# A change to a kernel

A Trainium2 kernel in raw Bass. Each change is traced through the code before it is run; then its result is given, and at the end why.

## The inputs

From the reference program:

~~~python
kernel_name = 'mk_gps_d1_gnn_r32_2ffeb4'
~~~

The reference program's inputs, by name, type and shape:

~~~text
x: float32 [512, 1024]
src: int32 [8192]
dst: int32 [8192]
L0_gnn_W_hh: float32 [2048, 1024]
L0_gnn_b_hh: float32 [1024]
L0_gnn_W_oo: float32 [2048, 1024]
L0_gnn_b_oo: float32 [1024]
L0_gnn_W_ho: float32 [2048, 1024]
L0_gnn_b_ho: float32 [1024]
L0_gnn_W_a: float32 [1024, 1]
L0_gnn_b_a: float32 [1]
L0_gnn_W_hn: float32 [2048, 1024]
L0_gnn_b_hn: float32 [1024]
L0_gnn_W_on: float32 [2048, 1024]
L0_gnn_b_on: float32 [1024]
L0_mix_w_qkv: float32 [1024, 3072]
L0_mix_b_qkv: float32 [3072]
L0_mix_w_proj: float32 [1024, 1024]
L0_mix_b_proj: float32 [1024]
L0_ffn_ln1_g: float32 [1024]
L0_ffn_ln1_b: float32 [1024]
L0_ffn_w1: float32 [128, 1024]
L0_ffn_b1: float32 [128]
L0_ffn_ln2_g: float32 [128]
L0_ffn_ln2_b: float32 [128]
L0_ffn_w2: float32 [1024, 128]
L0_ffn_b2: float32 [1024]
~~~

## The kernel

This version passes the check below. Parts that the changes do not touch are left out, as marked.

~~~python
import numpy as np
import concourse.bass as bass
from concourse import mybir
F32 = mybir.dt.float32
F32R = mybir.dt.float32r
BF16 = mybir.dt.bfloat16
FP16 = mybir.dt.float16
I32 = mybir.dt.int32
U32 = mybir.dt.uint32
ALU = mybir.AluOpType
ACT = mybir.ActivationFunctionType
AX = mybir.AxisListType
RMAX = bass.bass_isa.ReduceOp.max
RADD = bass.bass_isa.ReduceOp.add
P = 128
N = 512
D = 1024
H = 128
HEADS = 16
HD = D // HEADS
MT = N // P
KT = D // P
CW = 512
HALF = KT * CW // 2
E = 8192
ET = E // P
E_HH, E_OO = 256, 1280
T_HO = (E - E_HH - E_OO) // P
T_OO = E_OO // P
T_RAW = T_HO + T_OO
# ... lines 31 to 36 left out
LN_EPS = 1e-5
ROUND = 12582912.0
# ... lines 39 to 45 left out
BIASED = sorted(BIAS_ROW)
# ... lines 47 to 63 left out
T_EARLY = 36
SLOTS = 8
LAG = 2
SECOND = 2
LOADED = 4
# ... lines 69 to 76 stand in the diff
DEN8 = {(Q1, 0, 2): 0, (HN0, 1, 0): 1}
KV_AT = {(K1, 0, 0): 0, (Q0, 0, 0): 1}
def build(nc, x, src, dst, wt, bias_rows, bq, w_a, b_a, ln1_g, ln1_b, w1, b1, ln2_g, ln2_b, w2, b2, out):
    xn_d = nc.dram_tensor("xn_scratch", (MT, P, D), F32, kind="Internal").ap()
    table_d = nc.dram_tensor("edge_tables", (2 * 2 * N, D), F32, kind="Internal").ap()
    table_tiles = table_d.rearrange("(b m p) d -> b m p d", m=MT, p=P)
    top_d = nc.dram_tensor("node_top", (MT, P, D), F32, kind="Internal").ap()
    mix_d = nc.dram_tensor("mix_out", (MT, P, D), F32, kind="Internal").ap()
# ... lines 85 to 90 left out
    def sb(name, shape, dt, at=None):
        size = int(np.prod(shape[1:])) * mybir.dt.size(dt)
        return nc.alloc_sbuf_tensor_at(name, shape, dt, offset=region(size) if at is None else at)
# ... lines 94 to 103 left out
    w1_raw = sb("w1_raw", [P, D], F32, at_b)
    w2_raw = sb("w2_raw", [P, KT, H], F32, at_b + 4096)
    wq_tmp = sb("wq_tmp", [P, D], F32, at_b + 8192)
    feat_raw = sb("feat_raw", [P, 2, 2, D], F32, at_b)
    feat_dst_hi = sb("feat_dst_hi", [P, KT, E_HH], F32R, at_b)
    feat_dst_lo = sb("feat_dst_lo", [P, KT, E_HH], F32R, at_b + 8192)
    kbuf = sb("kbuf", [P, MT, CW], F32, at_b)
    vbuf = sb("vbuf", [P, MT, 4, P + 1], F32, at_b + 8192)
    qT1 = sb("qT1", [P, 4, N], F32, at_b)
    xn_raw = sb("xn_raw", [P, MT, D], F32, at_b)
    top = sb("top", [P, MT, D], F32, at_b)
    q8 = [sb(f"q8_{m}", [P, D], BF16, at_b + 4096 * m) for m in range(MT)]
    q8T = [sb(f"q8T_{m}", [P, KT, P], BF16, at_b + 4096 * m + 2048) for m in range(MT)]
    at_edge = region(4096 + 2048)
    wa_bc = sb("wa_bc", [P, D], F32, at_edge)
# ... lines 119 to 129 left out
    rows = sb("gathered_rows", [P, SLOTS, D], F32, at_big)
    dst_rows = sb("gathered_dst", [P, SECOND, D], F32, at_big + SLOTS * 4096)
# ... lines 132 to 138 left out
    x2 = sb("x2", [P, MT, D], F32, at_big)
    hbuf = sb("hbuf", [P, MT, D], F32, at_big + 16384)
# ... lines 141 to 162 left out
    g1_bc = sb("g1_bc", [P, D], F32, at_q)
    bb1_bc = sb("bb1_bc", [P, D], F32, at_q + 4096)
# ... lines 165 to 167 left out
    at_kv = region(8192)
    feat_src_lo = sb("feat_src_lo", [P, KT, E_HH], F32R, at_kv)
    tmp = sb("tmp", [P, 2, N], F32, at_kv)
    before16 = sb("before16", [P, P], FP16, at_kv)
    ones16 = sb("ones16", [P, P], FP16, at_kv + 256)
# ... lines 173 to 179 stand in the diff
    at_braw = region(2048)
    sel8 = sb("sel8", [P, 4, P], F32R, at_braw)
    q2 = [sb(f"q2_{m}", [P, H], BF16, at_braw + 512 * m) for m in range(MT)]
    q2T = [sb(f"q2T_{m}", [P, P], BF16, at_braw + 512 * m + 256) for m in range(MT)]
    at_bhl = region(4096)
    bias_bc = sb("bias_bc", [P, CW], F32, at_bhl)
# ... lines 186 to 189 left out
    iota = sb("iota", [P, N], FP16)
    ks8 = sb("ks8", [P, KT * 8], F32)
    rz = sb("rz", [P, N], F32, at_run + 2048)[64:72, :]
    z0 = sb("z0", [P, KT, P], F32, at_bhl)
# ... lines 194 to 196 left out
    zeros = sb("zeros", [P, P], FP16)
    w1T = sb("w1T", [P, KT, H], BF16)
    w2T = sb("w2T", [P, D], BF16)
    src_i = sb("src_i", [P, ET], I32)
    dst_i = sb("dst_i", [P, ET], I32)
    src_f = sb("src_f", [P, UT], F32)
    dst_f = sb("dst_f", [P, UT], F32)
    src_row = sb("src_row", [P, T_GATHERED], I32)
    dst_row = sb("dst_row", [P, T_GATHERED], I32)
    block_i = sb("block_i", [P, T_GATHERED], I32)
# ... lines 207 to 210 left out
    mx_e = sb("max_of_edge", [P, UT], F32)
    ex = sb("ex", [P, UT], F32)
    ex16 = sb("ex16", [P, UT], FP16)
    ex_hi = sb("ex_hi", [P, UT], F32)
    ex_lo = sb("ex_lo", [P, UT], F32)
# ... lines 216 to 222 stand in the diff
    wsum = sb("wsum", [P, 2], F32)
    wtot = sb("wtot", [P, 2], F32)
    wmean = sb("wmean", [P, 2], F32)
    wscale = sb("wscale", [P, 2], F32)
    wback = sb("wback", [P, 2], F32)
    mv2 = sb("mv2", [P, MT, 2], F32)
    bank_low = nc.alloc_psum_tensor("bank_low", [P, NB, CW], F32)
    bank_high = nc.alloc_psum_tensor("bank_high", [P, NB, CW], F32)
    bank = [t[:, i, :] for t in (bank_low, bank_high) for i in range(NB)]
    def sem(name):
        return nc.alloc_semaphore(name)
# ... lines 234 to 298 left out
    A_lo_done = sem("A_lo_done")
# ... lines 300 to 302 left out
    z0_done = sem("z0_done")
    bhn1_loaded = sem("bhn1_loaded")
    xnr_loaded = sem("xnr_loaded")
    xn_hi_done = sem("xn_hi_done")
    xn_lo_done = sem("xn_lo_done")
# ... lines 308 to 318 stand in the diff
    y_psum = sem("y_psum")
    y_read = sem("y_read")
    gelu_done = sem("gelu_done")
    q2_ready = sem("q2_ready")
    q2T_psum = sem("q2T_psum")
# ... lines 324 to 331 left out
    xT, feat_src, feat_dst = ([[t[:, k, :] for k in range(KT)] for t in pair]
                              for pair in ((xT_hi, xT_lo), (feat_src_hi, feat_src_lo), (feat_dst_hi, feat_dst_lo)))
    oT = [[t[:, :] for t in half] for half in (oT_hi, oT_lo)]
    one_up = iota[:, 1:P + 1]
# ... lines 336 to 346 left out
    def use_of(kind, a, j):
        return USES.index((kind, a, j))
# ... lines 349 to 383 left out
    def _(sp):
        def load_x(m):
            sp.dma_start(x_in[:, m, :], x[m]).then_inc(x_loaded[m], 16)
        def load_half(c, h):
            sp.dma_start(raw[:, h, :], wt[WEIGHTS[c], :, h * HALF:(h + 1) * HALF]).then_inc(raw_loaded[h], 16)
        def load_bias(c):
            if c in BIASED:
                sp.wait_ge(seeded, seeds_to(c)) if seeds_to(c) else None
                sp.dma_start(bias_bc[:, :], bias_rows[BIAS_ROW[c], 0].partition_broadcast(P)).then_inc(bias_loaded, 16)
        def store(slot, dram, ready):
            sp.wait_ge(*ready)
            sp.dma_start(dram, stage[:, slot, :]).then_inc(stage_stored[slot], 16)
        def load_x_part(c):
            col = 0 if c == PR0 else CW
            if c == PR0:
                sp.wait_ge(oT_lo_done, KT)
            else:
                sp.wait_ge(x_added, MT)
            for m in range(MT):
                sp.dma_start(x_part[:, m, :], x[m, :, col:col + CW]).then_inc(x_part_loaded, 16)
# ... lines 404 to 409 left out
        sp.dma_start(w1_raw[:, :], w1).then_inc(w12_loaded, 16)
        sp.dma_start(w2_raw[:, :, :], w2).then_inc(w12_loaded, 16)
        for h in range(2):
            sp.wait_ge(w_lo_done, h + 1)
            load_half(1, h)
        for m in range(MT):
            sp.wait_ge(xn_ready, m + 1)
            sp.dma_start(xn_d[m], xn[:, m, :]).then_inc(xn_stored, 16)
        def load_next(c, h):
            sp.wait_ge(w_lo_done, 2 * (c - 1) + h + 1)
            load_half(c, h)
        for c in range(TABLES):
            load_next(c + 2, 0)
            load_bias(c + 1)
            for m in range(MT):
                store(m % 2, table_tiles[2 * (c // 4) + 1 - c % 4 // 2, m, :, (c % 2) * CW:(c % 2 + 1) * CW], was_read(c, m))
            load_next(c + 2, 1)
        for c in range(TABLES, BON0):
# ... lines 428 to 432 left out
            if c == HN1:
                sp.wait_ge(prod_ready, FIRST[HN1] + HEAD)
                for m in range(MT):
                    sp.dma_start(xn_raw[:, m, :], xn_d[m]).then_inc(xnr_loaded, 16)
            if c in STORED:
                dram = mix_d if c in (PR0, PR1) else top_d
                col = 0 if c in (HN0, ON0, PR0) else CW
                for i, m in enumerate(ROWS[c]):
                    store((stored_no(c) + i) % 2, dram[m, :, col:col + CW], was_read(c, i))
# ... lines 442 to 446 left out
        for s in range(2):
            sp.wait_ge(stage_stored[s], 16 * (stored_no(ON1 + 1) // 2))
        sp.wait_ge(xn_lo_done, KT)
        for m in range(MT):
            sp.dma_start(top[:, m, :], top_d[m]).then_inc(top_loaded, 16)
        for m in range(MT):
            sp.wait_ge(z_psum, m + 1)
            sp.dma_start(x2[:, m, :], mix_d[m]).then_inc(mix_loaded[m], 16)
# ... lines 455 to 461 stand in the diff
        for h in range(2):
            sp.wait_ge(prod_ready, FIRST[BON0] + 5 + HEAD)
            sp.dma_start(bhn1[:, h, :], wt[BHN1, :, h * HALF:(h + 1) * HALF]).then_inc(bhn1_loaded, 16)
        for j, m in enumerate(ORDER):
            sp.wait_ge(o_done, 2 * (j + 1))
            sp.dma_start(out[m], hbuf[:, m, :]).then_inc(out_stored, 16)
        sp.wait_ge(out_stored, 16 * MT)
    @block.gpsimd
    def _(pool):
        pool.memset(ident[:, :], 0.0).then_inc(pool_step, 1)
        pool.memset(ident16[:, :], 0.0).then_inc(pool_step, 1)
        pool.iota(iota[:, :], pattern=[[1, N]], base=0, channel_multiplier=0,
                  allow_small_or_imprecise_dtypes=True).then_inc(consts_ready, 1)
        pool.memset(nhalf[:, :], -0.5).then_inc(consts_ready, 1)
# ... lines 476 to 492 left out
        for m in range(MT):
            pool.wait_ge(rstd_asked, m + 1)
            pool.tensor_tensor(sm[:, 1, m:m + 1], sm[:, 0, m:m + 1], nhalf[:, 0:1], ALU.pow).then_inc(rstd_done, 1)
# ... lines 496 to 500 left out
        for side, index in enumerate((src_i, dst_i)):
            for u in range(2):
                pool.indirect_dma_start(
                    feat_raw[:, side, u, :], None, xn_d.rearrange("m p d -> (m p) d"),
                    bass.IndirectOffsetOnAxis(ap=index[:, T_RAW + u:T_RAW + u + 1].bitcast(U32), axis=0),
# ... lines 506 to 508 left out
        def gather(t, dest, index, landed, op=ALU.bypass):
            nodes = 2 * N if t < S_HO else 4 * N
            pool.indirect_dma_start(
                dest, None, table_d[0:nodes, :],
                bass.IndirectOffsetOnAxis(ap=index[:, t:t + 1].bitcast(U32), axis=0), compute_op=op,
            ).then_inc(landed, 16)
        pool.wait_ge(idx_ready, 5)
        for t in range(T_GATHERED + LAG):
# ... lines 517 to 519 left out
            if t < T_GATHERED:
# ... lines 521 to 524 left out
                if t in ADDED_HERE:
                    n = ADDED_HERE.index(t)
# ... lines 527 to 532 left out
                pool.wait_ge(src_landed[s], 16 * (u // SLOTS + 1))
                gather(u, rows[:, s, :], dst_row, dst_landed[s], ALU.add)
        pool.wait_ge(edge_max, UT)
        pool.wait_ge(att_psum, KT)
        pool.partition_all_reduce(m_bc[:, :], run[:, :], P, RMAX).then_inc(max_done, 1)
# ... lines 538 to 551 stand in the diff
        act.dma_start(src_i[:, :], src).then_inc(small_loaded, 16)
        act.dma_start(dst_i[:, :], dst).then_inc(small_loaded, 16)
        act.dma_start(bq_sb[:, :], bq).then_inc(small_loaded, 16)
        act.dma_start(ba_sb[:, :], b_a.partition_broadcast(P)).then_inc(small_loaded, 16)
        act.dma_start(wa_bc[:, :], w_a.partition_broadcast(P)).then_inc(small_loaded, 16)
        steps = [0]
        def step(ins):
            steps[0] += 1
            ins.then_inc(act_step, 1)
            act.wait_ge(act_step, steps[0])
        def hi_half(c, h):
# ... lines 563 to 569 left out
            act.activation(w_half(c, h)[0], raw[:, h, :], ACT.Copy).then_inc(w_hi_done, 1)
        def transposed_hi(m):
            for g in range(2):
                act.wait_ge(xT_psum, 2 * m + g + 1)
                act.activation(piece(xT_hi, m, g), piece_psum(m, g), ACT.Copy).then_inc(xT_hi_done, 1)
        act.wait_ge(raw_loaded[0], 16)
        act.activation(w_hi[:, 0, :], raw[:, 0, :], ACT.Copy).then_inc(w_hi_done, 1)
        transposed_hi(0)
        act.wait_ge(raw_loaded[1], 16)
        act.activation(w_hi[:, 1, :], raw[:, 1, :], ACT.Copy).then_inc(w_hi_done, 1)
        transposed_hi(1)
        transposed_hi(2)
        def evac_stage(n, slot, free, b):
# ... lines 583 to 585 left out
            act.activation(stage[:, slot, :], bank[b][:, :], ACT.Copy).then_inc(evac_done, 1)
        def seed(c, i):
            for nc_, ni in seeds.get((c, i), ()):
                act.wait_ge(bias_loaded, 16 * (BIASED.index(nc_) + 1))
                act.wait_ge(*was_read(*bank_free[nc_, ni]))
                act.activation(bank[bank_of[nc_, ni]][:, :], bias_bc[:, :], ACT.Copy).then_inc(seeded, 1)
# ... lines 592 to 601 left out
        def split_feat(side):
            dest = (feat_src_hi, feat_dst_hi)[side]
            act.wait_ge(feat_psum, side + 1)
            for b in range(4):
                act.activation(dest[:, 2 * b:2 * b + 2, :].rearrange("p k e -> p (k e)"), bank[4 + b][:, :], ACT.Copy).then_inc(feat_hi_done, 1)
# ... lines 607 to 609 left out
        def copy_mlp_weights():
            for n, (b, dest) in enumerate(((4, w1T[:, :, :].rearrange("p k h -> p (k h)")), (5, w2T[:, :]))):
                act.wait_ge(wqT_psum, n + 1)
                act.activation(dest, bank[b][:, :].bitcast(BF16), ACT.Copy).then_inc(wqT_done, 1)
        def positive_part(c, i, use, dest, **by):
# ... lines 615 to 620 left out
            act.activation(dest, ps, ACT.Relu, bias=by.get("pos", 0.0)).then_inc(evac_done, 1)
            act.activation(t, t, ACT.Exp, scale=-1.0).then_inc(kq_exp_done, 1)
        def copy_kv(a):
            act.wait_ge(kv_psum, a + 1)
            act.wait_ge(kv_cleared, 1)
            for b in range(2):
                pv = bank[6 + b][:, :].rearrange("p (j e) -> p j e", j=2)
                for g in range(2):
                    r = slice(64 * g, 64 * g + 64)
                    act.activation(kvb[r, 4 * a + 2 * b:4 * a + 2 * b + 2, r], pv[r, :, r], ACT.Copy).then_inc(kvb_done, 1)
        def attend(a, j):
# ... lines 632 to 634 left out
            act.activation(tmp[:, u % 2, :], bank[6 + j % 2][:, :], ACT.Copy).then_inc(zb_copied, 1)
            act.wait_ge(tmp_used, u + 1)
            act.activation(oT_hi[4 * a + j][:, :], qT[a][:, j, :], ACT.Copy).then_inc(oT_hi_done, 1)
        act.wait_ge(dve_consts, 2)
        for c in range(TABLES, BON0):
# ... lines 640 to 657 left out
            for i, m in enumerate(ROWS[c]):
# ... lines 659 to 661 left out
                elif c in (V0, V1):
                    act.wait_ge(prod_ready, n + 1 + HEAD)
                    act.activation(vbuf[:, m, :, 0:P], bank[bank_of[c, i]][:, :].rearrange("p (j e) -> p j e", j=4), ACT.Copy).then_inc(evac_done, 1)
# ... lines 665 to 674 left out
            if c == ON0:
                act.wait_ge(xnr_loaded, 16 * MT)
                act.wait_ge(edge_dot, T_GATHERED)
                for k in range(KT):
                    act.activation(xn_hi[k][:, :, :], xn_raw[:, :, k * P:(k + 1) * P], ACT.Copy).then_inc(xn_hi_done, 1)
# ... lines 680 to 685 left out
        hi_half(BON1, 0)
        hi_half(BON1, 1)
        act.wait_ge(A_psum, 1)
        for b in range(NB):
            act.activation(A_raw[:, b, :], bank[4 + b][:, :], ACT.Copy, accum_out=den[:, b:b + 1]).then_inc(A_copied, 1)
# ... lines 691 to 696 stand in the diff
            act.activation(z0[:, k, :], bank[4 + k % 4][:, 0:P], ACT.Copy).then_inc(z0_done, 1)
        def copy_qT(j):
            act.wait_ge(qT_psum, j + 1)
            act.activation(q8T[ORDER[j]][:, :, :].rearrange("p k h -> p (k h)"), bank[4][:, :].bitcast(BF16), ACT.Copy).then_inc(qT_done, 1)
        def gelu(j):
            y = y1[ORDER[j]][:, :]
            act.wait_ge(y_read, j + 1)
            act.activation(y, y, ACT.Gelu).then_inc(gelu_done, 1)
# ... lines 705 to 716 stand in the diff
        copy_q2T(2)
        gelu(3)
        copy_q2T(3)
    @block.vector
    def _(dve):
        steps = [0]
        asked = [0]
        def step(ins):
            steps[0] += 1
            ins.then_inc(dve_step, 1)
            dve.wait_ge(dve_step, steps[0])
        def ask(ins):
            asked[0] += 1
            ins.then_inc(rstd_asked, 1)
            return asked[0]
        dve.memset(f32(sel8[64:128, :, :]), 0.0)
        dve.memset(ones16[:, :], 1.0)
        dve.memset(first_tile[:, 0, 0:1], 0.0)
        dve.memset(first_tile[:, 0, 1:2], float(S_HO))
        dve.memset(seg_ends[:, 0:1], 0.0)
        dve.memset(zeros[:, :], 0.0).then_inc(dve_consts, 1)
# ... lines 738 to 743 stand in the diff
            v, y, a, r = (sm[:, i, m:m + 1] for i in range(4))
            step(dve.tensor_tensor(a, y, y, ALU.mult))
            step(dve.tensor_tensor(a, a, v, ALU.mult))
            step(dve.tensor_scalar(a, a, -0.5, 1.5, ALU.mult, ALU.add))
            step(dve.tensor_tensor(r, y, a, ALU.mult))
            dve.tensor_scalar(xn[:, m, :], x_in[:, m, :], mv[:, m, 0:1], r, ALU.subtract, ALU.mult).then_inc(xn_ready, 1)
        def statistics(m):
# ... lines 751 to 753 left out
            step(dve.bn_aggr(mv[:, m, :], stats[:, m, :, :]))
            ask(dve.tensor_scalar(sm[:, 0, m:m + 1], mv[:, m, 1:2], LN_EPS, None, ALU.add))
        def lo_half(c, h):
            hi, lo = w_half(c, h)
            dve.wait_ge(w_hi_done, 2 * c + h + 1)
            dve.tensor_tensor(lo, raw[:, h, :], f32(hi), ALU.subtract).then_inc(w_lo_done, 1)
        def lo_first(h):
            dve.wait_ge(w_hi_done, h + 1)
            dve.tensor_tensor(w_lo[:, h, :], raw[:, h, :], f32(w_hi[:, h, :]), ALU.subtract).then_inc(w_lo_done, 1)
        def transposed_lo(m):
            for g in range(2):
                dve.wait_ge(xT_hi_done, 2 * m + g + 1)
                dve.tensor_tensor(piece(xT_lo, m, g), piece_psum(m, g), f32(piece(xT_hi, m, g)), ALU.subtract).then_inc(xT_lo_done, 1)
        def count_segments():
# ... lines 768 to 770 left out
            for b in range(1, NB):
                last = dve.tensor_scalar(above[:, b - 1, :], dst_raw[:, :], float(b * P), None, ALU.is_ge)
            step(last)
            dve.tensor_scalar(in_block[:, 0, :], above[:, 0, 0:T_RAW], -1.0, 1.0, ALU.mult, ALU.add)
            for b in range(1, NB - 1):
                dve.tensor_tensor(in_block[:, b, :], above[:, b - 1, 0:T_RAW], above[:, b, 0:T_RAW], ALU.subtract)
# ... lines 777 to 780 left out
            for k, last in enumerate((T_HO - 1, T_RAW - 1)):
                ins = dve.tensor_copy(ends[:, :, k], counted[:, :, last])
            step(ins)
            dve.tensor_tensor(seg_rows[:, :], seg_ends[:, 1:2 * NB + 1], seg_ends[:, 0:2 * NB], ALU.subtract).then_inc(seg_ready, 1)
        def place_edges():
# ... lines 786 to 794 left out
            for b in range(NB):
                for k, cols in enumerate((slice(0, T_HO), slice(T_HO, T_RAW))):
                    last = dve.scalar_tensor_tensor(out=placed[:, b, cols], in0=counted[:, b, cols], scalar=seg_offset[:, 2 * b + k:2 * b + k + 1],
# ... lines 798 to 810 left out
        def place_rows(t, n):
            cols = slice(t, t + n)
            first, w, values = (0, S_HO, ho_values[:, cols]) if t < T_HO else (S_HO, S_OO, oo_values[:, t - T_HO:t - T_HO + n])
            same = same_tile[:, 0:n, 0:w]
            dve.tensor_tensor(hot_place[:, cols, :], along(one_up, n, P), spread(place_no[:, cols], n, P), ALU.is_equal).then_inc(place_ready, 1)
            step(dve.tensor_tensor(same, along(iota[:, first:first + w], n, w), spread(tile_no[:, cols], n, w), ALU.is_equal))
            dve.tensor_tensor(values[:, :, 0, :], same, spread(src_raw[:, cols], n, w), ALU.mult).then_inc(place_ready, 1)
            dve.tensor_tensor(values[:, :, 1, :], same, spread(dst_1[:, cols], n, w), ALU.mult).then_inc(place_ready, 1)
            dve.wait_ge(place_ready, 3 * (t // PLACE + 1))
        def read_places():
            for k, (first, w) in enumerate(((0, S_HO), (S_HO, S_OO))):
                for b in range(1, NB):
                    edge = first_tile[:, b, k:k + 1]
                    if b == 1:
                        ins = dve.tensor_scalar(block_f[:, first:first + w], iota[:, first:first + w], edge, None, ALU.is_ge)
                    else:
                        ins = dve.scalar_tensor_tensor(out=block_f[:, first:first + w], in0=iota[:, first:first + w], scalar=edge,
# ... lines 828 to 831 left out
            for k, (first, w) in enumerate(((0, S_HO), (S_HO, S_OO))):
                cols, at = slice(first, first + w), 2 * first
                dve.tensor_copy(src_f[:, cols], bank[6][:, at:at + w])
                dve.tensor_scalar(src_row[:, cols], bank[6][:, at:at + w], float(2 * k * N), None, ALU.add).then_inc(idx_ready, 1)
                step(dve.tensor_scalar(dst_sorted[:, cols], bank[6][:, at + w:at + 2 * w], 1.0, None, ALU.mult))
                dve.tensor_scalar(dst_row[:, cols], dst_sorted[:, cols], 1.0, float((2 * k + 1) * N - 1), ALU.max, ALU.add).then_inc(idx_ready, 1)
            dve.scalar_tensor_tensor(out=dst_f[:, 0:T_GATHERED], in0=block_f[:, :], scalar=-float(P), in1=dst_sorted[:, :],
                                     op0=ALU.mult, op1=ALU.add).then_inc(idx_ready, 1)
# ... lines 840 to 856 left out
        dve.tensor_scalar(nbq[:, :], bq_sb[:, :], -1.0, None, ALU.mult).then_inc(dve_consts, 1)
# ... lines 858 to 879 left out
        for n, (w, dest) in enumerate(((w1_raw[:, :], w1T[:, :, :].rearrange("p k h -> p (k h)")), (w2_flat, w2T[:, :]))):
            step(dve.tensor_scalar(wq_tmp[:, :], w, wscale[:, n:n + 1], ROUND, ALU.mult, ALU.add))
            step(dve.tensor_scalar(wq_tmp[:, :], wq_tmp[:, :], ROUND + 1.0, ROUND - 1.0, ALU.min, ALU.max))
            ins = dve.tensor_scalar(dest, wq_tmp[:, :], ROUND, None, ALU.subtract)
            ins.then_inc(wq_done, 1)
# ... lines 885 to 889 left out
        def load_blocks(t):
            cols = block_i[0:1, t:t + LOADED]
# ... lines 892 to 917 left out
        def mask_others(t):
            w, nodes = (P, one_up) if t < T_GATHERED else (N, iota[:, :])
            dve.tensor_scalar(other[:, t % 2, 0:w], nodes, dst_f[:, t:t + 1], NEG, ALU.not_equal, ALU.mult).then_inc(edge_mask, 1)
# ... lines 921 to 938 left out
        def split_feat(side):
            dest, hi = ((feat_src_lo, feat_src_hi), (feat_dst_lo, feat_dst_hi))[side]
            for b in range(4):
                dve.wait_ge(feat_hi_done, 4 * side + b + 1)
                two = (slice(None), slice(2 * b, 2 * b + 2), slice(None))
                dve.tensor_tensor(dest[two].rearrange("p k e -> p (k e)"), bank[4 + b][:, :],
                                  f32(hi[two]).rearrange("p k e -> p (k e)"), ALU.subtract).then_inc(feat_lo_done, 1)
# ... lines 946 to 981 left out
        def attend(a, j):
            u = use_of("z", a, j)
            dve.wait_ge(zb_copied, 4 * a + j + 1)
            dve.tensor_tensor(qT[a][:, j, :], bank[4 + j % 2][:, :], tmp[:, u % 2, :], ALU.mult).then_inc(tmp_used, 1)
            dve.wait_ge(oT_hi_done, 4 * a + j + 1)
            dve.tensor_tensor(oT_lo[4 * a + j][:, :], qT[a][:, j, :], f32(oT_hi[4 * a + j][:, :]), ALU.subtract).then_inc(oT_lo_done, 1)
        def invert_den(a):
# ... lines 989 to 994 left out
            dve.tensor_tensor(rz_hl[96:104, :], rz, f32(rz_hl[64:72, :]), ALU.subtract).then_inc(rz_done, 1)
# ... lines 996 to 1001 left out
        def take_maximum(t, thrown_away):
# ... lines 1003 to 1009 left out
            dve.scalar_tensor_tensor(out=thrown_away[:, 0:w], in0=nodes, scalar=dst_f[:, t:t + 1], in1=best,
                                     op0=ALU.is_equal, op1=ALU.mult, accum_out=mx_e[:, t:t + 1]).then_inc(mx_gathered, 1)
# ... lines 1012 to 1017 left out
        for c in range(TABLES, ON1 + 1):
# ... lines 1019 to 1058 left out
            if c == ON0:
                for k in range(KT):
                    dve.wait_ge(xn_hi_done, k + 1)
                    dve.tensor_tensor(xn_lo[k][:, :, :], xn_raw[:, :, k * P:(k + 1) * P], f32(xn_hi[k][:, :, :]), ALU.subtract).then_inc(xn_lo_done, 1)
        lo_half(BON0, 1)
        def exponents(a, b):
            cols = slice(a, b)
            dve.wait_ge(mx_gathered, b + 2)
            step(dve.tensor_scalar(mx_e[:, cols], mx_e[:, cols], ba_sb[:, 0:1], None, ALU.add))
            step(dve.scalar_tensor_tensor(out=ex[:, cols], in0=logit[:, cols], scalar=ba_sb[:, 0:1], in1=mx_e[:, cols], op0=ALU.add, op1=ALU.subtract))
            dve.tensor_scalar(ex[:, cols], ex[:, cols], 0.0, None, ALU.min).then_inc(ex_asked, 1)
            dve.wait_ge(ex_done, 1 if a == 0 else 2)
            step(dve.tensor_copy(ex16[:, cols], ex[:, cols]))
            step(dve.tensor_copy(ex_hi[:, cols], ex16[:, cols]))
            step(dve.tensor_tensor(ex_lo[:, cols], ex[:, cols], ex_hi[:, cols], ALU.subtract))
        def hot_rows(t, s):
            if t >= 2:
                dve.wait_ge(hot_used, t - 1)
            w, nodes = (P, one_up) if t < T_GATHERED else (N, iota[:, :])
            dve.tensor_scalar(hot_src[:, s, :], iota[:, :], src_f[:, t:t + 1], None, ALU.is_equal).then_inc(hot_done, 1)
            dve.tensor_scalar(hot_hi[:, s, 0:w], nodes, dst_f[:, t:t + 1], ex_hi[:, t:t + 1], ALU.is_equal, ALU.mult).then_inc(hot_done, 1)
            dve.tensor_scalar(hot_lo[:, s, 0:w], nodes, dst_f[:, t:t + 1], ex_lo[:, t:t + 1], ALU.is_equal, ALU.mult).then_inc(hot_done, 1)
# ... lines 1081 to 1090 left out
        for h in range(2):
            dve.wait_ge(w_hi_done, 2 * BON1 + h + 1)
            hi, lo = w_half(BON1, h)
            for part in range(2):
                cols = slice(part * HALF // 2, (part + 1) * HALF // 2)
                ins = dve.tensor_tensor(lo[:, cols], raw[:, h, cols], f32(hi[:, cols]), ALU.subtract)
                if part:
                    ins.then_inc(w_lo_done, 1)
# ... lines 1099 to 1101 left out
        for b in range(NB):
# ... lines 1103 to 1105 left out
            dve.tensor_scalar(A_raw[:, b, :], A_raw[:, b, :], rden[:, b:b + 1], None, ALU.mult).then_inc(A_scaled, 1)
        for s in range(MT):
            dve.wait_ge(A_hi_done, s + 1)
            dve.tensor_tensor(AT_lo[:, s, :], bank[s][:, :], f32(AT_hi[:, s, :]), ALU.subtract).then_inc(A_lo_done, 1)
        for k in range(KT):
# ... lines 1111 to 1128 stand in the diff
            return sm[:, i, m:m + 1]
        def rstd_wait(n):
            dve.wait_ge(rstd_done, n)
        def quantise(h, amax_col, scale_col, back_col, m, which, dest):
# ... lines 1133 to 1138 stand in the diff
            return dve.tensor_scalar(dest, h, ROUND + 127.0, ROUND, ALU.min, ALU.subtract)
        def asked_no(m, which):
            return MT + POWERS.index((m, which)) + 1
# ... lines 1142 to 1164 stand in the diff
            dve.scalar_tensor_tensor(out=y1[m][:, :], in0=bank[5][:, 0:H], scalar=small(6, m), in1=b1_bc[:, :], op0=ALU.mult,
                                     op1=ALU.add).then_inc(y_read, 1)
        def norm_hidden(j):
            m = ORDER[j]
            y, yn = y1[m][:, :], y2[m][:, :]
# ... lines 1170 to 1172 left out
            ask(dve.tensor_scalar(small(8, m), mv2[:, m, 1:2], LN_EPS, None, ALU.add))
            step(dve.scalar_tensor_tensor(out=yn, in0=y, scalar=mv2[:, m, 0:1], in1=g2_bc[:, :], op0=ALU.subtract, op1=ALU.mult))
        def quantise_hidden(j):
            m = ORDER[j]
            yn = y2[m][:, :]
            rstd_wait(asked_no(m, "r3"))
            step(dve.scalar_tensor_tensor(out=yn, in0=yn, scalar=small(9, m), in1=bb2_bc[:, :], op0=ALU.mult, op1=ALU.add))
# ... lines 1180 to 1186 stand in the diff
                dve.scalar_tensor_tensor(out=hbuf[:, m, col], in0=bank[7 if c == 0 else 3][:, :], scalar=small(12, m),
# ... lines 1188 to 1222 stand in the diff
        pe.sem_inc(prod_ready, HEAD)
        pe.wait_ge(consts_ready, 6)
        pe.wait_ge(dve_consts, 1)
        def transpose_rows(m):
            pe.wait_ge(xn_ready, m + 1)
            if m >= 2:
                pe.wait_ge(xT_lo_done, 2 * (m - 1))
            for k in range(KT):
                ins = pe.transpose(piece_psum(m, k // 4)[:, k % 4, :], xn[:, m, k * P:(k + 1) * P], ident[:, :])
                if k % 4 == 3:
                    ins.then_inc(xT_psum, 1)
        def split_product(dest, pairs, start, stop):
            last = None
            for i, (lh, ll, rh, rl) in enumerate(pairs):
                last_one = stop and i == len(pairs) - 1
                pe.matmul(dest, lh, rh, start=start and i == 0, stop=False, skip_group_check=True)
                pe.matmul(dest, lh, rl, start=False, stop=False, skip_group_check=True)
                last = pe.matmul(dest, ll, rh, start=False, stop=last_one, skip_group_check=True)
            return last
        def half_product(b, c, h, m, lhs, start, stop, each_k=None):
            hi, lo = w_half(c, h)
            for k in range(4 * h, 4 * h + 4):
                if each_k:
                    each_k(k)
                cols = slice((k % 4) * CW, (k % 4 + 1) * CW)
                pair = (lhs[0][k][:, m * P:(m + 1) * P], lhs[1][k][:, m * P:(m + 1) * P], hi[:, cols], lo[:, cols])
                last = split_product(bank[b][:, :], [pair], start and k % 4 == 0, stop and k % 4 == 3)
            return last
        def half_product_q(b, c, h, i):
            hi, lo = w_half(c, h)
            pairs = []
            for k in range(4 * h, 4 * h + 4):
                cols = slice((k % 4) * CW + i * P, (k % 4) * CW + (i + 1) * P)
                pairs.append((hi[:, cols], lo[:, cols], xT_hi[:, k, :], xT_lo[:, k, :]))
            return split_product(bank[b][:, :], pairs, h == 0, h == 1)
        def first_chunk():
            for m in range(MT):
                pe.wait_ge(evac_done, m + 1)
                for h in range(2):
                    last = half_product(m, 0, h, m, xT, h == 0, h == 1, lambda k: wait_first(m, k))
                    if m == MT - 1 and h == 0:
                        last.then_inc(first_halves, 1)
                last.then_inc(prod_ready, 1)
        def chunk_product(c, lhs, before=None):
            for h in range(2):
                pe.wait_ge(w_lo_done, 2 * c + h + 1)
                for i, m in enumerate(ROWS[c]):
# ... lines 1270 to 1272 left out
                    if c in (Q0, Q1):
                        last = half_product_q(b, c, h, i)
                    else:
                        last = half_product(b, c, h, m, lhs, h == 0 and c not in BIASED and c not in (HHB0, HHB1),
                                            h == 1 and c not in (HHT0, HHT1), before if i == 0 else None)
                    if h:
                        last.then_inc(prod_ready, 1)
                    elif i == len(ROWS[c]) - 1:
                        last.then_inc(first_halves, 1)
# ... lines 1282 to 1287 left out
        def transpose_feat(side):
# ... lines 1289 to 1293 left out
            for k in range(KT):
                for u in range(2):
                    ins = pe.transpose(bank[4 + k // 2][:, (k % 2) * E_HH + u * P:(k % 2) * E_HH + (u + 1) * P],
                                       feat_raw[:, side, u, k * P:(k + 1) * P], ident[:, :])
            ins.then_inc(feat_psum, 1)
# ... lines 1299 to 1311 left out
        def sort_edges():
            pe.wait_ge(place_ready, 3 * (T_HO // PLACE + 1))
            for t in range(T_RAW):
                values = ho_values[:, t] if t < T_HO else oo_values[:, t - T_HO]
                out = bank[6][:, 0:2 * S_HO] if t < T_HO else bank[6][:, 2 * S_HO:2 * T_GATHERED]
                last = pe.matmul(out, hot_place[:, t, :], values.rearrange("p v t -> p (v t)"), start=t in (0, T_HO), stop=t in (T_HO - 1, T_RAW - 1))
            last.then_inc(place_psum, 1)
# ... lines 1319 to 1328 left out
        def transpose_mlp_weights():
            pe.wait_ge(feat_lo_done, 8)
            pe.wait_ge(wq_done, 2)
            for k in range(KT):
                last = pe.transpose(bank[4][:, :].bitcast(BF16)[:, k * P:(k + 1) * P], w1T[:, k, :], ident16[:, :])
            last.then_inc(wqT_psum, 1)
            for k in range(KT):
                last = pe.transpose(bank[5][:, :].bitcast(BF16)[:, k * P:(k + 1) * P], w2T[:, k * H:(k + 1) * H], ident16[:, :])
            last.then_inc(wqT_psum, 1)
        def kv_product(a):
# ... lines 1339 to 1344 left out
            for j in range(4):
                cols = slice(j * P, (j + 1) * P)
                for m in range(MT):
                    last = pe.matmul(bank[6 + j // 2][:, (j % 2) * 256:(j % 2) * 256 + P + 1], kbuf[:, m, cols], vbuf[:, m, j, :],
                                     start=m == 0, stop=m == MT - 1)
            last.then_inc(kv_psum, 1)
        def den8(a):
# ... lines 1352 to 1356 left out
            for j in range(4):
                pair = 4 * a + j
                last = pe.matmul(bank[7][0:8, :], ks8[:, 8 * pair:8 * pair + 8], qT[a][:, j, :], start=j == 0, stop=j == 3)
            last.then_inc(den8_psum, 1)
# ... lines 1361 to 1383 left out
        for c in range(TABLES, BON0):
# ... lines 1385 to 1388 left out
            lhs = {PR0: oT, PR1: oT, HHT0: feat_src, HHT1: feat_src, HHB0: feat_dst, HHB1: feat_dst}.get(c, xT)
# ... lines 1390 to 1393 left out
        for s in range(MT):
            pe.matmul(bank[4 + s][:, :], zeros[:, :], iota[:, :], start=True, stop=True)
        for t in range(T_GATHERED):
            if t % LOADED == 0:
                cols = block_i[0:1, t:t + LOADED]
                _, block_of = nc.values_load_multi_w_load_instructions(cols, engines=[mybir.EngineType.PE], min_val=0, max_val=NB - 1)
            out = bank_high[:, bass.ds(block_of[t % LOADED], 1), :].rearrange("p b n -> p (b n)")
            pe.wait_ge(hot_done, 3 * (t + 1))
            pe.matmul(out, hot_hi[:, t % 2, 0:P], hot_src[:, t % 2, :], start=False, stop=True, skip_group_check=True)
            pe.matmul(out, hot_lo[:, t % 2, 0:P], hot_src[:, t % 2, :], start=False, stop=True, skip_group_check=True).then_inc(hot_used, 1)
        for t in range(T_GATHERED, UT):
            pe.wait_ge(hot_done, 3 * (t + 1))
            for b in range(NB):
                pe.matmul(bank[4 + b], hot_hi[:, t % 2, b * P:(b + 1) * P], hot_src[:, t % 2, :], start=False, stop=True, skip_group_check=True)
                last = pe.matmul(bank[4 + b], hot_lo[:, t % 2, b * P:(b + 1) * P], hot_src[:, t % 2, :], start=False, stop=True, skip_group_check=True)
            last.then_inc(hot_used, 1)
        pe.matmul(bank[7][:, :], zeros[:, :], iota[:, :], start=False, stop=True, skip_group_check=True).then_inc(A_psum, 1)
        pe.wait_ge(evac_done, evac_no(ON1, 2) + HEAD)
        pe.wait_ge(evac_done, evac_no(HN1, 0) + HEAD)
        for b in range(NB):
            pe.wait_ge(A_scaled, b + 1)
            for s in range(MT):
                last = pe.transpose(bank[s][:, b * P:(b + 1) * P], A_raw[:, b, s * P:(s + 1) * P], ident[:, :])
# ... lines 1417 to 1422 stand in the diff
                pe.wait_ge(z0_done, k - 3)
            pe.wait_ge(xn_lo_done, k + 1)
            pairs = [(xn_hi[k][:, s, :], xn_lo[k][:, s, :], AT_hi[:, s, :], AT_lo[:, s, :]) for s in range(MT)]
            split_product(bank[4 + k % 4][:, :], pairs, True, True).then_inc(z_psum, 1)
        def up(j):
            m = ORDER[j]
            pe.wait_ge(q_ready, j + 1)
# ... lines 1430 to 1434 left out
            for k in range(KT):
                last = pe.transpose(bank[4][:, :].bitcast(BF16)[:, k * P:(k + 1) * P], q8[m][:, k * P:(k + 1) * P], ident16[:, :])
            last.then_inc(qT_psum, 1)
# ... lines 1438 to 1440 left out
            for k in range(KT):
                last = pe.matmul(bank[5][:, 0:H], q8T[m][:, k, :], w1T[:, k, :], start=k == 0, stop=k == KT - 1)
            last.then_inc(y_psum, 1)
        def down(j):
            m = ORDER[j]
# ... lines 1446 to 1448 left out
            pe.transpose(bank[6][:, 0:P // 2].bitcast(BF16), q2[m][:, :], ident16[:, :]).then_inc(q2T_psum, 1)
            pe.wait_ge(q2T_done, j + 1)
            for c in range(2):
                if j >= 1:
                    pe.wait_ge(o_done, 2 * j + c - 1)
# ... lines 1454 to 1461 stand in the diff
                        if c == 0:
                            pe.wait_ge(z0_done, KT)
                            pe.wait_ge(raw_loaded[k // 4], 16 * (BHN0 + 1))
# ... lines 1465 to 1477 stand in the diff
        bottom(0, 1)
        bottom(1, 0)
        bottom(1, 1)
        up(0)
# ... lines 1482 to 1493 left out
def kernel(**inputs):
# ... lines 1495 to 1498 left out
    def chunk(w, col):
        return w[:, col:col + CW].reshape(KT, P, CW).transpose(1, 0, 2).reshape(P, KT * CW)
    def halves(w):
        return [w[0:D], w[D:2 * D]]
    chunks = []
    for kind in ("ho", "oo"):
        for w in halves(arr(f"L0_gnn_W_{kind}")):
            chunks += [chunk(w, 0), chunk(w, CW)]
    qkv = arr("L0_mix_w_qkv")
    wq, wk, wv = qkv[:, 0:D], qkv[:, D:2 * D], qkv[:, 2 * D:3 * D]
    hn, on, pr = halves(arr("L0_gnn_W_hn")), halves(arr("L0_gnn_W_on")), arr("L0_mix_w_proj")
    hh = halves(arr("L0_gnn_W_hh"))
    chunks += [chunk(hh[0], 0), chunk(hh[1], 0), chunk(hh[0], CW), chunk(hh[1], CW),
               chunk(wk, 0), chunk(hn[0], 0), chunk(wv, 0), chunk(hn[0], CW), chunk(wk, CW), chunk(wv, CW), chunk(wq, 0), chunk(wq, CW),
               chunk(on[0], 0), chunk(on[0], CW), chunk(pr, 0), chunk(pr, CW),
               chunk(on[1], 0), chunk(on[1], CW), chunk(hn[1], 0), chunk(hn[1], CW)]
    bqkv = arr("L0_mix_b_qkv")
    b_hn, b_on, b_pr = arr("L0_gnn_b_hn"), arr("L0_gnn_b_on"), arr("L0_mix_b_proj")
    bk, bv = bqkv[D:2 * D], bqkv[2 * D:3 * D]
# ... lines 1518 to 1552 left out
~~~

## The check

Each version is built for the chip and then run in the instruction-level simulator with its race detector on. The run must end, and the outputs must be finite and agree with the reference within bounds. A version can fail by a data race, a semaphore race, a deadlock, NaN or inf, wrong values, a read of memory that it has not written, or a refusal by the build. The simulator fills memory that was never written with NaN and refuses most reads of bytes that still belong to an earlier tile.

## Change 1, to the kernel above

~~~diff
--- before.py
+++ after.py
@@ -69,8 +69,7 @@
 ADDED_HERE = [t for t in range(T_GATHERED) if t % 2]
 HEAD = 4
 ORDER = [1, 2, 3, 0]
-POWERS = [(ORDER[j], r) for j, r in ((0, "r1"), (0, "r2"), (1, "r1"), (1, "r2"), (0, "r3"), (2, "r1"), (2, "r2"), (1, "r3"),
-                                     (3, "r1"), (3, "r2"), (2, "r3"), (3, "r3"))]
+POWERS = [(ORDER[j], r) for j, r in ((0, "r1"), (1, "r1"), (0, "r3"), (2, "r1"), (1, "r3"), (3, "r1"), (2, "r3"), (3, "r3"))]
 USES = [("k", a, j) for a in range(2) for j in range(4)] + [("q", 0, j) for j in range(4)] + [("z", 0, j) for j in range(4)] + \
        [("q", 1, j) for j in range(4)] + [("z", 1, j) for j in range(4)]
 ATTEND = {(Q1, 1, 0): [(0, 0), (0, 1)], (Q1, 1, 1): [(0, 2), (0, 3)], (PR0, 0, 1): [(1, 0), (1, 1)], (PR0, 0, 2): [(1, 2), (1, 3)]}
@@ -173,7 +172,6 @@
     x_part = sb("x_part", [P, MT, CW], F32, at_kv)
     kvb = sb("kvb", [P, KT, P], F32, at_kv + 4096)
     AT_lo = sb("AT_lo", [P, MT, N], F32R, at_kv)
-    b2_bc = sb("b2_bc", [P, D], F32, at_kv)
     b1_bc = sb("b1_bc", [P, H], F32, at_kv + 4096)
     g2_bc = sb("g2_bc", [P, H], F32, at_kv + 4608)
     bb2_bc = sb("bb2_bc", [P, H], F32, at_kv + 5120)
@@ -216,7 +214,9 @@
     bq_sb = sb("bq_sb", [P, KT], F32)
     nbq = sb("nbq", [P, KT], F32)
     ba_sb = sb("ba_sb", [P, 1], F32)
-    nhalf = sb("nhalf", [P, MT], F32)
+    nhalf = sb("nhalf", [P, 1], F32)
+    round_up = sb("round_up", [P, 1], F32)
+    row_0 = sb("row_0", [P, 1], I32)
     stats = sb("stats", [P, MT, 2, 6], F32)
     mv = sb("mv", [P, MT, 2], F32)
     sm = sb("small", [P, 16, MT], F32)
@@ -308,11 +308,15 @@
     x_part_loaded = sem("x_part_loaded")
     x_added = sem("x_added")
     mix_loaded = [sem(f"mix_loaded{m}") for m in range(MT)]
+    banks_open = sem("banks_open")
     top_loaded = sem("top_loaded")
+    top_seeded = sem("top_seeded")
     bc_loaded = sem("bc_loaded")
     bot_evac = sem("bot_evac")
     x2_done = sem("x2_done")
-    xb_done = sem("xb_done")
+    xb_done = [sem(f"xb_done{j}") for j in range(MT)]
+    scale_ready = sem("scale_ready")
+    scaled = sem("scaled")
     q_ready = sem("q_ready")
     qT_psum = sem("qT_psum")
     qT_done = sem("qT_done")
@@ -455,7 +459,6 @@
         sp.wait_ge(z_psum, KT)
         sp.dma_start(g1_bc[:, :], ln1_g.partition_broadcast(P)).then_inc(bc_loaded, 16)
         sp.dma_start(bb1_bc[:, :], ln1_b.partition_broadcast(P)).then_inc(bc_loaded, 16)
-        sp.dma_start(b2_bc[:, :], b2.partition_broadcast(P)).then_inc(bc_loaded, 16)
         sp.dma_start(b1_bc[:, :], b1.partition_broadcast(P)).then_inc(bc_loaded, 16)
         sp.dma_start(g2_bc[:, :], ln2_g.partition_broadcast(P)).then_inc(bc_loaded, 16)
         sp.dma_start(bb2_bc[:, :], ln2_b.partition_broadcast(P)).then_inc(bc_loaded, 16)
@@ -538,14 +541,16 @@
         def power(n):
             pool.wait_ge(rstd_asked, n + MT + 1)
             m, which = POWERS[n]
-            src_c, dst_c = {"r1": (0, 1), "r2": (2, 3), "r3": (8, 9)}[which]
+            src_c, dst_c = {"r1": (0, 3), "r3": (8, 9)}[which]
             pool.tensor_tensor(sm[:, dst_c, m:m + 1], sm[:, src_c, m:m + 1], nhalf[:, 0:1], ALU.pow).then_inc(rstd_done, 1)
         for n, (m, which) in enumerate(POWERS):
             power(n)
-            if which == "r2":
-                pool.wait_ge(bc_loaded, 16 * 6)
+            if which == "r1":
                 pool.wait_ge(x2_done, ORDER.index(m) + 1)
-                pool.tensor_tensor(x2[:, m, :], x2[:, m, :], b2_bc[:, :], ALU.add).then_inc(xb_done, 1)
+                pool.indirect_dma_start(
+                    x2[:, m, :], None, b2.rearrange("(o d) -> o d", o=1),
+                    bass.IndirectOffsetOnAxis(ap=row_0[:, 0:1].bitcast(U32), axis=0), compute_op=ALU.add,
+                ).then_inc(xb_done[ORDER.index(m)], 16)
     @block.scalar
     def _(act):
         act.sem_inc(evac_done, HEAD)
@@ -691,6 +696,20 @@
         for s in range(MT):
             act.wait_ge(AT_psum, s + 1)
             act.activation(AT_hi[:, s, :], bank[s][:, :], ACT.Copy).then_inc(A_hi_done, 1)
+        def seed_top(q):
+            m, col = ORDER[q // 2], q % 2 * CW
+            if q == 0:
+                act.wait_ge(top_loaded, 16 * MT)
+                act.wait_ge(banks_open, 1)
+            if q >= 3:
+                act.wait_ge(bot_evac, q - 2)
+            act.activation(bank[q % 3][:, :], top[:, m, col:col + CW], ACT.Copy).then_inc(top_seeded, 1)
+        def scale_rows(j):
+            act.wait_ge(scale_ready, j + 1)
+            h = hbuf[:, ORDER[j], :]
+            act.activation(h, h, ACT.Identity, scale=sm[:, 5, ORDER[j]:ORDER[j] + 1], bias=round_up[:, 0:1]).then_inc(scaled, 1)
+        for q in range(3):
+            seed_top(q)
         for k in range(KT):
             act.wait_ge(z_psum, k + 1)
             act.activation(xT_hi[:, k, :], bank[4 + k % 4][:, :], ACT.Copy).then_inc(z_hi_done, 1)
@@ -705,12 +724,21 @@
         def copy_q2T(j):
             act.wait_ge(q2T_psum, j + 1)
             act.activation(q2T[ORDER[j]][:, :], bank[6][:, 0:P // 2].bitcast(BF16), ACT.Copy).then_inc(q2T_done, 1)
+        seed_top(3)
+        seed_top(4)
+        scale_rows(0)
         copy_qT(0)
+        seed_top(5)
+        seed_top(6)
         gelu(0)
+        scale_rows(1)
         copy_qT(1)
         copy_q2T(0)
+        seed_top(7)
         gelu(1)
+        scale_rows(2)
         copy_qT(2)
+        scale_rows(3)
         gelu(2)
         copy_qT(3)
         copy_q2T(1)
@@ -738,6 +766,8 @@
         dve.memset(run[:, :], NEG).then_inc(dve_step, 1)
         dve.memset(ks8[:, :], 0.0)
         dve.memset(f32(rz_hl[64:128, :]), 0.0)
+        dve.memset(round_up[:, :], ROUND)
+        dve.memset(row_0[:, :], 0)
         steps[0] += 1
         def normalise(m):
             dve.wait_ge(rstd_done, m + 1)
@@ -1111,18 +1141,16 @@
             dve.wait_ge(z_hi_done, k + 1)
             dve.wait_ge(z0_done, k + 1)
             dve.tensor_tensor(xT_lo[:, k, :], bank[4 + k % 4][:, :], f32(xT_hi[:, k, :]), ALU.subtract).then_inc(z_lo_done, 1)
-        dve.wait_ge(top_loaded, 16 * MT)
         def finish_rows(j):
             m = ORDER[j]
             for c in range(2):
                 q = 2 * j + c
                 cols = slice(c * CW, (c + 1) * CW)
                 dve.wait_ge(prod_ready, FIRST[BON0] + q + 1 + HEAD)
-                dve.tensor_tensor(top[:, m, cols], bank[q % 3][:, :], top[:, m, cols], ALU.add).then_inc(bot_evac, 1)
                 dve.wait_ge(mix_loaded[m], 16)
+                dve.scalar_tensor_tensor(out=x2[:, m, cols], in0=bank[q % 3][:, :], scalar=0.0, in1=x2[:, m, cols],
+                                         op0=ALU.max, op1=ALU.add).then_inc(bot_evac, 1)
                 dve.wait_ge(bot_evac, q + 1)
-                step(dve.scalar_tensor_tensor(out=x2[:, m, cols], in0=top[:, m, cols], scalar=0.0, in1=x2[:, m, cols],
-                                              op0=ALU.max, op1=ALU.add))
                 ins = dve.bn_stats(stats[:, m, c, :], x2[:, m, cols])
             step(ins)
         def small(i, m):
@@ -1133,6 +1161,10 @@
             step(dve.tensor_reduce(small(amax_col, m), h, AX.X, ALU.max, apply_absolute_value=True))
             step(dve.tensor_scalar(small(amax_col, m), small(amax_col, m), 1e-5, None, ALU.max))
             step(dve.reciprocal(small(scale_col, m), small(amax_col, m)))
+            if which == 0:
+                dve.tensor_scalar(small(scale_col, m), small(scale_col, m), 127.0, None, ALU.mult).then_inc(scale_ready, 1)
+                dve.tensor_scalar(small(back_col, m), small(amax_col, m), wback[:, which:which + 1], None, ALU.mult)
+                return None
             step(dve.tensor_scalar(small(scale_col, m), small(scale_col, m), 127.0, None, ALU.mult))
             dve.tensor_scalar(small(back_col, m), small(amax_col, m), wback[:, which:which + 1], None, ALU.mult)
             step(dve.tensor_scalar(h, h, small(scale_col, m), ROUND, ALU.mult, ALU.add))
@@ -1142,23 +1174,21 @@
         def norm_in(j):
             m = ORDER[j]
             step(dve.bn_aggr(mv[:, m, :], stats[:, m, :, :]))
-            ask(dve.tensor_scalar(small(0, m), mv[:, m, 1:2], LN_EPS, None, ALU.add))
-            dve.wait_ge(bc_loaded, 16 * 6)
+            ask(dve.tensor_scalar(small(0, m), mv[:, m, 1:2], 1.0 + LN_EPS, LN_EPS * LN_EPS, ALU.mult, ALU.add))
+            dve.wait_ge(bc_loaded, 16 * 5)
             dve.scalar_tensor_tensor(out=hbuf[:, m, :], in0=x2[:, m, :], scalar=mv[:, m, 0:1], in1=g1_bc[:, :],
                                      op0=ALU.subtract, op1=ALU.mult).then_inc(x2_done, 1)
-        def norm_again(j):
-            m = ORDER[j]
-            rstd_wait(asked_no(m, "r1"))
-            step(dve.tensor_tensor(small(2, m), small(1, m), small(1, m), ALU.mult))
-            ask(dve.tensor_scalar(small(2, m), small(2, m), mv[:, m, 1:2], LN_EPS, ALU.mult, ALU.add))
         def quantise_in(j):
             m = ORDER[j]
             h = hbuf[:, m, :]
-            rstd_wait(asked_no(m, "r2"))
-            step(dve.tensor_tensor(small(3, m), small(3, m), small(1, m), ALU.mult))
+            rstd_wait(asked_no(m, "r1"))
             dve.wait_ge(x2_done, j + 1)
             step(dve.scalar_tensor_tensor(out=h, in0=h, scalar=small(3, m), in1=bb1_bc[:, :], op0=ALU.mult, op1=ALU.add))
-            quantise(h, 4, 5, 6, m, 0, q8[m][:, :]).then_inc(q_ready, 1)
+            quantise(h, 4, 5, 6, m, 0, None)
+        def round_in(j):
+            m = ORDER[j]
+            dve.wait_ge(scaled, j + 1)
+            dve.tensor_scalar(q8[m][:, :], hbuf[:, m, :], ROUND + 127.0, ROUND, ALU.min, ALU.subtract).then_inc(q_ready, 1)
         def hidden(j):
             m = ORDER[j]
             dve.wait_ge(y_psum, j + 1)
@@ -1180,7 +1210,7 @@
             quantise(yn, 10, 11, 12, m, 1, q2[m][:, :]).then_inc(q2_ready, 1)
         def mlp_out(j):
             m = ORDER[j]
-            dve.wait_ge(xb_done, j + 1)
+            dve.wait_ge(xb_done[j], 16)
             for c in range(2):
                 col = slice(c * CW, (c + 1) * CW)
                 dve.wait_ge(o_psum, 2 * j + c + 1)
@@ -1188,35 +1218,35 @@
                                          in1=x2[:, m, col], op0=ALU.mult, op1=ALU.add).then_inc(o_done, 1)
         finish_rows(0)
         norm_in(0)
-        norm_again(0)
         quantise_in(0)
         finish_rows(1)
+        round_in(0)
         norm_in(1)
+        quantise_in(1)
         hidden(0)
-        norm_again(1)
         norm_hidden(0)
-        quantise_in(1)
+        round_in(1)
+        finish_rows(2)
         quantise_hidden(0)
-        finish_rows(2)
         norm_in(2)
         hidden(1)
-        norm_again(2)
-        mlp_out(0)
         norm_hidden(1)
         quantise_in(2)
+        mlp_out(0)
         finish_rows(3)
+        round_in(2)
         norm_in(3)
-        norm_again(3)
         quantise_hidden(1)
         quantise_in(3)
         hidden(2)
         norm_hidden(2)
+        round_in(3)
         quantise_hidden(2)
+        mlp_out(1)
         hidden(3)
         norm_hidden(3)
-        mlp_out(1)
+        mlp_out(2)
         quantise_hidden(3)
-        mlp_out(2)
         mlp_out(3)
     @block.tensor
     def _(pe):
@@ -1417,6 +1447,9 @@
                 if b == NB - 1:
                     last.then_inc(AT_psum, 1)
         pe.wait_ge(A_lo_done, MT)
+        for b in range(3):
+            ins = pe.matmul(bank[b][:, :], zeros[:, :], iota[:, :], start=True, stop=True)
+        ins.then_inc(banks_open, 1)
         for k in range(KT):
             if k >= 4:
                 pe.wait_ge(z_lo_done, k - 3)
@@ -1454,8 +1487,7 @@
                 pe.matmul(bank[7 if c == 0 else 3][:, :], q2T[m][:, :], w2T[:, c * CW:(c + 1) * CW], start=True, stop=True).then_inc(o_psum, 1)
         def bottom(j, c):
             q = 2 * j + c
-            if q >= 3:
-                pe.wait_ge(bot_evac, q - 2)
+            pe.wait_ge(top_seeded, q + 1)
             if ORDER[j] == 0:
                 for k in range(KT):
                     if k % 4 == 0:
@@ -1465,13 +1497,13 @@
                         else:
                             pe.wait_ge(bhn1_loaded, 32)
                     w = (raw, bhn1)[c][:, k // 4, (k % 4) * CW:(k % 4 + 1) * CW]
-                    last = pe.matmul(bank[q % 3][:, :], z0[:, k, :], w, start=k == 0, stop=k == KT - 1)
+                    last = pe.matmul(bank[q % 3][:, :], z0[:, k, :], w, start=False, stop=k == KT - 1, skip_group_check=True)
                 last.then_inc(prod_ready, 1)
                 return
             chunk = (BON0, BON1)[c]
             pe.wait_ge(w_lo_done, 2 * (chunk + 1))
             for h in range(2):
-                last = half_product(q % 3, chunk, h, ORDER[j], xT, h == 0, h == 1,
+                last = half_product(q % 3, chunk, h, ORDER[j], xT, False, h == 1,
                                     (lambda k: pe.wait_ge(z_lo_done, k + 1)) if q == 0 else None)
             last.then_inc(prod_ready, 1)
         bottom(0, 0)
~~~

### Trace

**Step 1. The hunks in order.**
- `POWERS` drops the four "r2" entries, leaving 8.
- `b2_bc` is removed from `at_kv`.
- `nhalf` shrinks to [P,1]. `round_up` (F32) and `row_0` (I32) are added, [P,1] each.
- Semaphores: `banks_open`, `top_seeded`, `scale_ready`, `scaled` are new, and `xb_done` becomes four.
- SP loads one row fewer on `bc_loaded`.
- Pool: `power` writes column 3 for "r1", then an indirect accumulate DMA adds b2 to `x2`.
- ACT: `seed_top` writes banks 0..2 from `top`, and `scale_rows` rewrites `hbuf` in place.
- DVE: two memsets are added. `finish_rows` loses one op per half, `norm_again` goes, `round_in` is split off, and the call order changes.
- PE: three opening matmuls on banks 0..2. `bottom` waits `top_seeded` and never starts a group.

**Step 2. Does one power replace two?** The old product was (v+e)^-½ · (v/(v+e)+e)^-½. The bracket product is v + e(v+e) = v(1+e) + e². The new line computes `1.0 + LN_EPS, LN_EPS * LN_EPS, ALU.mult, ALU.add`, which is the same quantity. `(0, 3)` puts the power in column 3, and `quantise_in` reads `small(3, m)`. The algebra holds.

**Step 3. Do the asks follow POWERS?** The DVE calls give norm_in(0), norm_in(1), norm_hidden(0), norm_in(2), norm_hidden(1), norm_in(3), norm_hidden(2), norm_hidden(3). POWERS reads r1:0, r1:1, r3:0, r1:2, r3:1, r1:3, r3:2, r3:3. First trip: `rstd_asked` 5 answers n=0. Middle: n=3 needs 8, which is norm_in(2). Last: n=7 needs 12. All match.

**Step 4. Are the accumulate bits set under the seeds?** PE runs `zeros` × `iota` with start=True on banks 0, 1, 2, 128 partitions and 512 columns, so every bit is set and the data is 0. Both operands have their own allocation and finite values. As the Trainium skill's PSUM page says, an ACT write leaves the bits alone, and a matmul without first_mm adds where they are set. `seed_top` writes fp32, a legal width. In the printed code banks 0..2 see only `bottom` afterwards: up uses 4 and 5, down uses 6, 7 and 3. `half_product(..., False, h == 1` gives start=False at every k, and the z0 branch has start=False too. The sum is top + product.

**Step 5. Who else holds banks 0..2?** The opening follows `pe.wait_ge(A_lo_done, MT)`. Each A_lo read follows A_hi, so both readers have finished. seed 0 waits `banks_open`, whose increment is on the last of three in-order matmuls. seed 3 waits bot_evac 1, the DVE read of bank 0 for q=0. seed 5 waits 3 (q=2, bank 2), and seed 7 waits 5 (q=4, bank 1). PE enters q only at top_seeded q+1. No two engines meet in a bank.

**Step 6. `top` shares bytes with q8 and q8T.** q8_1 lies on `top[:, 1, 0:512]`, and q8T_1 on the other half. `round_in(0)` writes q8_1; DVE passed prod_ready for q=0 and 1, whose matmuls waited for top_seeded 1 and 2. ACT itself wrote those seeds before `copy_qT`, and it waits on a PE chain in between. Last row: seed 7 precedes bottom(3,1), finish_rows(3), then round_in(3). The overlay is protected by that chain.

**Step 7. `finish_rows`.** One PSUM input and one SBUF input, elementwise in place, is legal. mix_loaded[m] is now waited for before the write. `dve.wait_ge(bot_evac, q + 1)` stands before bn_stats, so the read-after-write has its semaphore.

**Step 8. `scale_rows`.** The scale operand's writer carries `scale_ready`, after a stepped reciprocal and a stepped reduce of `h`. ACT computes scale·h + ROUND with one rounding; DVE rounded the product first. That moves at most values close to a half, by one quantum. `round_up` was written by DVE far earlier, before many stepped DVE ops. ACT in-place write to `hbuf`, then `scaled` j+1, then `round_in` reads. `small(6, m)` has no step of its own. Before hidden(0) stands finish_rows(1)'s step, and before hidden(3) stand norm_hidden(2)'s steps.

**Step 9. The b2 DMA.** Pool waits for x2_done j+1, the last DVE read of `x2[:, m]` until mlp_out. bn_stats precedes it under a step. Every partition reads row 0 from `row_0`, memset to 0 and ordered by the same x2_done. A repeated source row is allowed; each destination element is named once. Accumulation from Pool in fp32 is the form `gather` already takes. mlp_out waits `xb_done[j]` 16, one semaphore per transfer, so increments from different DMAs cannot mix. `b2` is used with `partition_broadcast` like the other one-dimensional rows, which fits the "(o d)" pattern.

**Step 10. Counts.** SP issues g1, bb1, b1, g2, bb2: 5 × 16, and DVE waits `16 * 5`. `b1_bc`, `g2_bc`, `bb2_bc` are read after that wait. `steps[0] += 1` still counts only the `run` memset, since the new memsets carry no increment. Column 12 bytes replace 16, but each column takes a region of its own rounded up to 32 bytes, so space grows by 64 bytes a partition.

**Step 11. Can the queues block?** seeds 0..2 need top_loaded, which SP issues before any z_psum wait, and banks_open, which needs only A work. PE bottom(1,1) needs seed 3, so bot_evac 1 from finish_rows(0): satisfied. ACT seed 4 needs 2, then scale_rows(0) needs quantise_in(0). DVE finish_rows(1) and round_in(0) follow, then PE up(0), copy_qT(0). seeds 5 and 6 need bot_evac 3 and 4, already given. gelu(0) needs hidden(0); scale_rows(1) needs quantise_in(1), earlier on DVE. ACT's `copy_q2T(0)` stands before `seed_top(7)`, so PE must issue down(0) before bottom(3,1). DVE's `finish_rows(3)` before `round_in(2)` likewise wants bottom(3,·) before up(2), and finish_rows(2) before quantise_hidden(0) wants bottom(2,·) before down(0). Those PE calls are in lines 1482 to 1493, left out, and unchanged. The printed start puts bottom(1,·) ahead of up(0), which agrees with that shape but proves nothing for the rest.

**Step 12. The tail.** scale_rows(3) needs quantise_in(3), which precedes hidden(2), so gelu(2) is not starved. mlp_out(1) now precedes hidden(3). down(1) needs q2_ready 2 and copy_q2T(1), after copy_qT(3), fed by round_in(3): earlier on DVE. gelu(3) sits behind copy_q2T(2), fed by quantise_hidden(2). down(2)'s matmuls want o_done 3 and 4, from mlp_out(1). mlp_out(2) then closes, and down(3) wants 5 and 6. No printed cycle.

**Step 13. Weighing.** No printed line gives a fault. The riskiest new access is the ACT seed in banks 0..2, closed by the start=True opening and `pe.wait_ge(top_seeded, q + 1)`. The remaining exposure is a deadlock through the unseen PE call order around down(0) and bottom(3,1). The forecast is a pass.

Verdict before the run: it passes the check (chance of passing: 79 in 100).

### Result

The version passed the check. It also gave the right result on a Trainium2 chip.

## Why change 1 passed

A near version failed with a semaphore race:

~~~text
SemaphoreRace: DVE (I-5674) waits for semaphore $204 xb_done >= 16, which can be met by Pool (I-1115) (incremented it to 16) and also by Pool (I-1129) (incremented it to 48): on hardware the wait may pass after either.
~~~

From that version to this one:

~~~diff
--- before.py
+++ after.py
@@ -309,4 +309,5 @@
     x_added = sem("x_added")
     mix_loaded = [sem(f"mix_loaded{m}") for m in range(MT)]
+    banks_open = sem("banks_open")
     top_loaded = sem("top_loaded")
     top_seeded = sem("top_seeded")
@@ -314,5 +315,5 @@
     bot_evac = sem("bot_evac")
     x2_done = sem("x2_done")
-    xb_done = sem("xb_done")
+    xb_done = [sem(f"xb_done{j}") for j in range(MT)]
     scale_ready = sem("scale_ready")
     scaled = sem("scaled")
@@ -550,5 +551,5 @@
                     x2[:, m, :], None, b2.rearrange("(o d) -> o d", o=1),
                     bass.IndirectOffsetOnAxis(ap=row_0[:, 0:1].bitcast(U32), axis=0), compute_op=ALU.add,
-                ).then_inc(xb_done, 16)
+                ).then_inc(xb_done[ORDER.index(m)], 16)
     @block.scalar
     def _(act):
@@ -700,5 +701,5 @@
             if q == 0:
                 act.wait_ge(top_loaded, 16 * MT)
-                act.wait_ge(A_lo_done, MT)
+                act.wait_ge(banks_open, 1)
             if q >= 3:
                 act.wait_ge(bot_evac, q - 2)
@@ -1210,5 +1211,5 @@
         def mlp_out(j):
             m = ORDER[j]
-            dve.wait_ge(xb_done, 16 * (j + 1))
+            dve.wait_ge(xb_done[j], 16)
             for c in range(2):
                 col = slice(c * CW, (c + 1) * CW)
@@ -1447,4 +1448,7 @@
                     last.then_inc(AT_psum, 1)
         pe.wait_ge(A_lo_done, MT)
+        for b in range(3):
+            ins = pe.matmul(bank[b][:, :], zeros[:, :], iota[:, :], start=True, stop=True)
+        ins.then_inc(banks_open, 1)
         for k in range(KT):
             if k >= 4:
~~~

The near version broke at b2's addition. The old kernel did it with a Pool `tensor_tensor`, whose completions count `xb_done` by 1. The change makes each row tile an indirect DMA that adds 16.

In the near version all four shared one semaphore, and DVE waited `xb_done, 16 * (j + 1)`. Pool issues the next add after `x2_done`, without waiting for the last to land. On DVE, norm_in(0), norm_in(1) and norm_in(2) all stand before mlp_out(0), so three DMAs, 48 in all, can be in flight at the wait for 16. norm_in(3) comes after that wait, so the fourth cannot. The message shows this: a wait for 16 met by I-1115 at 16 or I-1129 at 48, likely the adds for j = 0 and j = 2.

The rule is in the message and on the skill's DMA page: engines post their increments independently, so a later DMA's increments can fill an earlier one's count. mlp_out(0) could then read `x2` before b2 landed.

Here `.then_inc(xb_done[ORDER.index(m)], 16)` and `dve.wait_ge(xb_done[j], 16)` give each semaphore one DMA, so only full landing meets the wait. The wrong value itself was not run.

The trace in hindsight. The forecast was right. Step 9 decided it: "one semaphore per transfer, so increments from different DMAs cannot mix" is what the near version's message confirms. Steps 11 and 12 rested partly on left-out PE calls between up(0) and the end; the pass settles that their order does not deadlock. Step 13 ranked the PSUM seeds as the riskiest access, while the near run broke on the b2 count. The near version also lacked the start=True opening and `banks_open`; its message says nothing about them, so no run shown tells whether they were needed.

To carry over. When an in-order compute step becomes a DMA, check whether a second DMA on the same semaphore can be issued before the consumer's wait and before the first DMA has landed; if it can, a cumulative count below the total of the DMAs issued by then does not identify which transfer landed.
